# A change to a kernel

A Trainium2 kernel in raw Bass. Each change is traced through the code before it is run; then its result is given, and at the end why.

## The inputs

From the reference program:

~~~python
kernel_name = 'mk_xattn_seq_d1_seqx_r4_36b155'
~~~

The reference program's inputs, by name, type and shape:

~~~text
x: float32 [1, 2048, 256]
ctx_768: float32 [1, 1601, 192]
L0_xattn_Wq1: float32 [256, 1024]
L0_xattn_Wk1: float32 [256, 1024]
L0_xattn_Wv1: float32 [256, 1024]
L0_xattn_Wo1: float32 [1024, 256]
L0_xattn_bo1: float32 [256]
L0_xattn_Wq2: float32 [256, 1024]
L0_xattn_Wk2: float32 [192, 1024]
L0_xattn_Wv2: float32 [192, 1024]
L0_xattn_Wo2: float32 [1024, 256]
L0_xattn_bo2: float32 [256]
L0_xattn_Wp: float32 [256, 2048]
L0_xattn_bp: float32 [2048]
L0_xattn_Wf: float32 [1024, 256]
L0_xattn_bf: float32 [256]
L0_xattn_g1: float32 [256]
L0_xattn_b1: float32 [256]
L0_xattn_g2: float32 [256]
L0_xattn_b2: float32 [256]
L0_xattn_g3: float32 [256]
L0_xattn_b3: float32 [256]
~~~

## The kernel

This version passes the check below. Parts that the changes do not touch are left out, as marked.

~~~python
from contextlib import ExitStack
import concourse.bass as bass
from concourse import mybir
FP32 = mybir.dt.float32
FP32R = mybir.dt.float32r
ALU = mybir.AluOpType
ACT = mybir.ActivationFunctionType
AX = mybir.AxisListType
P = 128
HALF = P // 2
BANK = 512
TOKENS, DIM, CTX_TOKENS, CTX_DIM = 2048, 256, 1601, 192
HEADS, HEAD_DIM = 16, 64
INNER = HEADS * HEAD_DIM
FF = 1024
EPS = 1e-5
SCALE = HEAD_DIM ** -0.5
DIM_TILES = DIM // P
TOKEN_TILES = TOKENS // P
CHUNKS = TOKENS // BANK
PAIRS = HEADS // 2
UNITS = PAIRS * CHUNKS
PERIOD = 2 * CHUNKS
Q_TILES = BANK // P
MAX_TILES = 2 * Q_TILES * 4
RING = 4
CTX_TILES = -(-CTX_TOKENS // P)
CTX_LAST = CTX_TOKENS - (CTX_TILES - 1) * P
FF_TILES = FF // P
class Unit:
    def __init__(self, layer, u, i=None):
        self.layer, self.u, self.i = layer, u, i
# ... lines 33 to 46 left out
    def at(self, value, per_period):
        return value if self.i is None else self.i * per_period + value
    def norm(self, half):
        if self.i is None:
            return {(0, 30, 0): (1, 0), (0, 31, 0): (1, 1), (1, 0, 0): (1, 2), (1, 0, 1): (1, 3),
                    (1, 30, 0): (2, 0), (1, 31, 0): (2, 1), (1, 31, 1): (2, 2), (1, 32, 0): (2, 3),
                    }.get((self.layer, self.u, half))
def units(eng, layer):
    yield Unit(layer, 0)
    loops = (UNITS - 1) // PERIOD
    with eng.Fori(0, loops) as i:
        for u in range(1, PERIOD + 1):
            yield Unit(layer, u, i)
    for u in range(1 + loops * PERIOD, UNITS):
        yield Unit(layer, u)
class Attention:
    def __init__(self, layer, keys, key_chunks, max_chunks, key_rows, slots, recip_steps, max_steps, dve_adds,
                 norm_slots=None, norm_recip_steps=None):
        self.layer, self.keys = layer, keys
# ... lines 66 to 77 left out
    def jobs_at(self, unit, t):
        names = []
        for slot, name in self.norm_slots if unit.norm(1) else self.slots:
            if slot == t:
                if name in ("q", "row0", "row1") and not unit.has_next:
                    continue
                if name in ("kv0", "kv1"):
# ... lines 85 to 94 left out
    def recips_at(self, unit, t):
        steps = self.norm_recip_steps if unit.norm(1) else self.recip_steps
        return 0 if unit.first else steps.count(t)
    def added(self, unit, t):
        return unit.at(unit.u * self.adds + max(t, 1), PERIOD * self.adds)
FIRST_JOBS = ["k0", "k1", "k2", "k3", "q", "v0", "v1", "v2", "v3", "row0", "row1"]
LAST_JOBS = ["sum", "y0", "y1", "ln0", "ln1"]
class Jobs:
    def __init__(self, layers):
        order = [(0, -1, name) for name in FIRST_JOBS]
        for A in layers:
            for u in range(UNITS):
                for t in range(A.steps):
                    order += [(A.layer, u, name) for name in A.jobs_at(Unit(A.layer, u), t)]
        order += [(1, UNITS, name) for name in LAST_JOBS]
        self.numbers = {job: n for n, job in enumerate(order)}
        self.per_period = [self.numbers[l, PERIOD + 1, "q"] - self.numbers[l, 1, "q"] for l in range(2)]
        self.splits = {job: sum(1 for j in order[:n] if j[2][0] in "qk") for n, job in enumerate(order)}
    def number(self, unit, name):
        return unit.at(self.numbers[unit.layer, unit.u, name], self.per_period[unit.layer])
    def taken(self, unit, name, back=0):
        n = self.numbers[unit.layer, unit.u, name] - back
        return n % 2, unit.at(n // 2 + 1, self.per_period[unit.layer] // 2)
    def split(self, unit, name):
        return unit.at(self.splits[unit.layer, unit.u, name], PERIOD + 8)
    def last_turned(self, unit, half):
        turns = [n + 1 for job, n in self.numbers.items() if job[2] in ("ln1", "ln3")]
        number = self.numbers[unit.layer, unit.u, f"ln{2 * half}"]
        return max(n for n in turns if n <= number)
    def sums_read(self, unit):
        per_period = self.per_period[unit.layer]
        if unit.i is None:
            layer, u = (unit.layer, unit.u - 1) if unit.u > 0 else (0, UNITS - 1)
            return self.numbers[layer, u, "sum"] + 1
        if unit.u > 1:
            return unit.at(self.numbers[unit.layer, unit.u - 1, "sum"] + 1, per_period)
        return unit.at(self.numbers[unit.layer, PERIOD, "sum"] + 1 - per_period, per_period)
def wait(eng, sem, value):
    if not isinstance(value, int) or value > 0:
        eng.wait_ge(sem, value)
def xattn_block(nc, x, ctx_768, Wq1, Wk1, Wv1, Wo1, bo1, Wq2, Wk2, Wv2, Wo2, bo2, Wp, bp, Wf, bf,
                g1, b1, g2, b2, g3, b3, out):
    self_attn = Attention(
        0, TOKENS, [(BANK * j, BANK) for j in range(4)], [(BANK * j, BANK) for j in range(4)], [P, P],
        [(0, "q"), (1, "kv0"), (5, "kv1"), (7, "ln0"), (7, "ln1"), (8, "row0"), (8, "sum"), (13, "row1"),
         (14, "y0"), (15, "y1")],
        [9, 10, 12, 13],
        [0, 0, 2, 3, 3, 3, 3, 3, 3, 3, 3, 3, 3, 0, 0, 0], [])
    width = -(-CTX_TOKENS // 8) * 2
    cross_attn = Attention(
        1, CTX_TOKENS, [(BANK * j, min(BANK, CTX_TOKENS - BANK * j)) for j in range(4)],
        [(min(j * (width - 2), CTX_TOKENS - width), width) for j in range(4)], [P, CTX_DIM - P],
        [(0, "q"), (1, "kv0"), (2, "kv1"), (7, "ln0"), (7, "ln1"), (8, "row0"), (8, "sum"), (11, "row1"),
         (12, "y0"), (12, "y1")],
        [9, 10, 10, 11],
        [0, 0, 3, 4, 4, 4, 4, 4, 4, 4, 1, 0, 0], [],
        [(0, "q"), (2, "kv0"), (3, "sum"), (7, "ln0"), (7, "ln1"), (8, "y0"), (9, "y1"), (10, "row0"),
         (11, "row1"), (12, "kv1"), (12, "ln2"), (12, "ln3")],
        [4, 5, 5, 6])
    assert cross_attn.max_chunks[-1][0] + width == CTX_TOKENS
    layers = [self_attn, cross_attn]
    jobs = Jobs(layers)
    x_dram = x.rearrange("b (t p) d -> p (b t) d", p=P)
    out_dram = out.rearrange("b (t p) d -> p (b t) d", p=P)
    ctx_rows = ctx_768.rearrange("b t d -> (b t) d")
    wq_dram = [w.rearrange("(c p) n -> p c n", p=P) for w in (Wq1, Wq2)]
    wo_dram = [w.rearrange("(r p) n -> p r n", p=P) for w in (Wo1, Wo2)]
    ctx = ExitStack()
    with ctx:
        def sb(name, shape, dtype=FP32, stack=ctx):
            return stack.enter_context(nc.sbuf_tensor(name, shape, dtype))
        def sem(name):
            return ctx.enter_context(nc.semaphore(name))
        x_sb = sb("x_sb", [P, TOKEN_TILES, DIM])
        xn_t = sb("xn_t", [P, DIM_TILES, TOKENS])
        ctx_t = sb("ctx_t", [P, 2, CTX_TOKENS])
        q_hi = [[sb(f"q_hi{b}{a}", [P, BANK], FP32R) for a in range(2)] for b in range(2)]
        q_lo = [[sb(f"q_lo{b}{a}", [HALF + 1, BANK], FP32R) for a in range(2)] for b in range(2)]
        v_sb = sb("v_sb", [P, 2, TOKEN_TILES, P])
        probs = sb("probs", [P, RING, 2, BANK])
        sums = sb("sums", [P, 2, 2, BANK])
        w_q = [[sb(f"w_q{l}{b}", [P, DIM_TILES, P]) for b in range(2)] for l in range(2)]
        w_k = [[sb(f"w_k{l}{b}", [P, DIM_TILES, P]) for b in range(2)] for l in range(2)]
        w_v = [[sb(f"w_v{l}{b}", [P, DIM_TILES, P]) for b in range(2)] for l in range(2)]
        w_o = [[sb(f"w_o{l}{b}", [P, DIM]) for b in range(2)] for l in range(2)]
        o_raw = sb("o_raw", [P, 2, BANK])
        o_norm = sb("o_norm", [P, BANK])
        sum_recip = sb("sum_recip", [P, BANK])
        part_max = sb("part_max", [P, 2 * Q_TILES, 4])
        query_max = sb("query_max", [P, 2 * Q_TILES])
        max_rows = [sb(f"max_rows{a}", [Q_TILES, P], FP32R) for a in range(2)]
        ident = sb("ident", [P, P])
        ones = sb("ones", [P, P])
        one_row = sb("one_row", [1, BANK])
        eps_col = sb("eps_col", [P, 1])
        gains = sb("gains", [P, 3, DIM_TILES])
        shifts = sb("shifts", [P, 3, DIM_TILES])
        bias_b = sb("bias_b", [P, 3, DIM])
        bp_sb = sb("bp_sb", [P, 2 * FF_TILES])
        norm_stage = sb("norm_stage", [P, Q_TILES, DIM])
        stats = sb("stats", [P, TOKEN_TILES, 6])
        moments = sb("moments", [P, TOKEN_TILES, 2])
        std = sb("std", [P, TOKEN_TILES])
        rstd = sb("rstd", [P, TOKEN_TILES])
        attn_memory = ExitStack()
        k_hi_lo, k_hi_one = [], []
        for b in range(2):
            k_hi_lo.append([sb(f"k_hi_lo{b}{a}", [P, TOKENS], FP32R, attn_memory) for a in range(2)])
            k_hi_one.append([sb(f"k_hi_one{b}{a}", [HALF + 1, TOKENS], FP32R, attn_memory) for a in range(2)])
        attn_memory.close()
        w_p = sb("w_p", [P, DIM_TILES, 2 * FF])
        w_f = sb("w_f", [P, FF_TILES, DIM])
        gelu_sb = sb("gelu_sb", [P, 4, BANK])
        hidden = sb("hidden", [P, FF_TILES, BANK])
        xn_stage = probs[:, :, :, :].rearrange("p r a n -> p (r a n)").rearrange("p (t d) -> p t d", d=DIM)
        v_place = v_sb[:, 1, :, :].rearrange("p t n -> p (t n)")
        norm_place = norm_stage[:, :, :].rearrange("p t d -> p (t d)")
        STAGED = TOKENS // CTX_DIM
        ctx_stage = [place[:, 0:n * CTX_DIM].rearrange("p (t d) -> p t d", d=CTX_DIM)
                     for place, n in ((v_place, STAGED), (norm_place, CTX_TILES - STAGED))]
        def ctx_tile(t):
            return ctx_stage[t // STAGED][:, t % STAGED, :]
        def bank(name):
            return ctx.enter_context(nc.psum_tensor(name, [P, BANK], FP32))
        score_banks = [bank(f"scores{n}") for n in range(2)]
        max_banks = [bank(f"max_scores{n}") for n in range(3)]
        out_bank = bank("attn_out")
        work_banks = [bank(f"work{n}") for n in range(2)]
        four_banks = work_banks + score_banks
        ff_banks = max_banks + [out_bank]
        x_loaded = [sem(f"x_loaded{g}") for g in range(4)]
        ctx_loaded = sem("ctx_loaded")
        vec_loaded = sem("vec_loaded")
        ff_loaded = sem("ff_loaded")
        qkv_loaded = [[sem(f"qkv_loaded{l}{b}") for b in range(2)] for l in range(2)]
        wo_loaded = [[sem(f"wo_loaded{l}{b}") for b in range(2)] for l in range(2)]
        consts_set = sem("consts_set")
        ident_zeroed = sem("ident_zeroed")
        ident_ready = sem("ident_ready")
        key_ones = sem("key_ones")
        stats_done = sem("stats_done")
        moments_done = sem("moments_done")
        std_done = sem("std_done")
        rstd_done = sem("rstd_done")
        normalised = sem("normalised")
        xn_turned = sem("xn_turned")
        xn_ready = sem("xn_ready")
        ctx_turned = sem("ctx_turned")
        ctx_ready = sem("ctx_ready")
        bias_added = sem("bias_added")
        scores_ready = [sem(f"scores_ready{l}") for l in range(2)]
        probs_ready = [sem(f"probs_ready{l}") for l in range(2)]
        values_used = [sem(f"values_used{l}") for l in range(2)]
        max_tile_ready = sem("max_tile_ready")
        max_tile_taken = sem("max_tile_taken")
        head_max_ready = sem("head_max_ready")
        work_ready = sem("work_ready")
        work_taken = [sem(f"work_taken{n}") for n in range(2)]
        queries_doubled = sem("queries_doubled")
        keys_doubled = sem("keys_doubled")
        rows_placed = [sem(f"rows_placed{a}") for a in range(2)]
        hi_ready = sem("hi_ready")
        sums_added = [sem(f"sums_added{l}") for l in range(2)]
        out_copied = sem("out_copied")
        out_normed = sem("out_normed")
        gate_ready = sem("gate_ready")
        up_ready = sem("up_ready")
        gelu_done = sem("gelu_done")
        hidden_done = sem("hidden_done")
        down_ready = sem("down_ready")
        result_ready = sem("result_ready")
        out_stored = sem("out_stored")
        QKV_DMAS = [3, 5]
        def job_bank(unit, name):
            number = jobs.numbers[unit.layer, unit.u, name]
            return four_banks[number % 4] if unit.u < 0 and name[0] != "r" else work_banks[number % 2]
        def wait_taken(eng, unit, name, back=0):
            parity, value = jobs.taken(unit, name, back)
            wait(eng, work_taken[parity], value)
        def taken(unit, name):
            return work_taken[jobs.taken(unit, name)[0]]
        block = ctx.enter_context(nc.Block())
        @block.sync
        def _(sp):
            def load_qkv(l, b, cols):
                s = qkv_loaded[l][b]
                sp.dma_start(w_q[l][b][:, :, :], wq_dram[l][:, :, cols]).then_inc(s, 16)
                for w, dram in ((w_k, (Wk1, Wk2)[l]), (w_v, (Wv1, Wv2)[l])):
                    if l == 0:
                        sp.dma_start(w[l][b][:, :, :],
                                     dram.rearrange("(c p) n -> p c n", p=P)[:, :, cols]).then_inc(s, 16)
                    else:
                        for c, rows in enumerate(cross_attn.key_rows):
                            sp.dma_start(w[l][b][0:rows, c, :], dram[c * P:c * P + rows, cols]).then_inc(s, 16)
            for g in range(4):
                sp.dma_start(x_sb[:, 4 * g:4 * g + 4, :], x_dram[:, 4 * g:4 * g + 4, :]).then_inc(x_loaded[g], 16)
            for n, (g, b) in enumerate(((g1, b1), (g2, b2), (g3, b3))):
                sp.dma_start(gains[:, n, :], g.rearrange("(c p) -> p c", p=P), allow_slow_non_contiguous=True).then_inc(vec_loaded, 16)
                sp.dma_start(shifts[:, n, :], b.rearrange("(c p) -> p c", p=P), allow_slow_non_contiguous=True).then_inc(vec_loaded, 16)
            for n, b in enumerate((bo1, bo2, bf)):
                sp.dma_start(bias_b[:, n, :], b.partition_broadcast(P)).then_inc(vec_loaded, 16)
            sp.dma_start(bp_sb[:, :], bp.rearrange("(f p) -> p f", p=P), allow_slow_non_contiguous=True).then_inc(vec_loaded, 16)
            load_qkv(0, 0, slice(0, P))
            whole = CTX_TILES - 1
            for part, first, last in ((0, 0, STAGED), (1, STAGED, whole)):
                sp.dma_start(ctx_stage[part][:, 0:last - first, :],
                             ctx_rows[first * P:last * P, :].rearrange("(t p) d -> p t d", p=P)).then_inc(ctx_loaded, 16)
            sp.dma_start(ctx_tile(whole)[0:CTX_LAST, :], ctx_rows[whole * P:CTX_TOKENS, :]).then_inc(ctx_loaded, 16)
            sp.wait_ge(consts_set, 1)
            for b in range(2):
                for a in range(2):
                    for n in range(TOKENS // BANK):
                        sp.dma_start(k_hi_one[b][a][HALF:HALF + 1, n * BANK:(n + 1) * BANK].bitcast(FP32),
                                     one_row[:, :]).then_inc(key_ones, 16)
            load_qkv(0, 1, slice(P, 2 * P))
            for l in range(2):
                for b in range(2):
                    sp.dma_start(w_o[l][b][:, :], wo_dram[l][:, b, :]).then_inc(wo_loaded[l][b], 16)
            for b in range(2):
                load_qkv(1, b, slice(b * P, b * P + P))
            def attention(l, A):
                def job(unit, name):
                    nxt = unit.next
                    if name == "q":
                        sp.wait_ge(hi_ready, jobs.split(unit, name) + 1)
                        for a in range(2):
                            q = q_hi[nxt % 2][a]
                            sp.dma_start(q[HALF:P, :].bitcast(FP32), q[0:HALF, :].bitcast(FP32)).then_inc(queries_doubled, 16)
                    elif name[0] == "k":
                        sp.wait_ge(hi_ready, jobs.split(unit, name) + 1)
                        start, width = layers[unit.next_pair_layer].key_chunks[int(name[1])]
                        b = unit.next_pair % 2
                        for a in range(2):
                            sp.dma_start(k_hi_one[b][a][0:HALF, start:start + width].bitcast(FP32),
                                         k_hi_lo[b][a][0:HALF, start:start + width].bitcast(FP32)).then_inc(keys_doubled, 16)
                    elif name[:3] == "row":
                        a = int(name[3])
                        wait_taken(sp, unit, name)
                        for i in range(Q_TILES):
                            sp.dma_start(q_lo[nxt % 2][a][HALF:HALF + 1, i * P:(i + 1) * P].bitcast(FP32),
                                         max_rows[a][i:i + 1, :].bitcast(FP32)).then_inc(rows_placed[a], 16)
                if l == 0:
                    for name in FIRST_JOBS:
                        job(Unit(0, -1), name)
                for unit in units(sp, l):
                    if l == 1 and unit.u == UNITS - CHUNKS:
                        sp.wait_ge(scores_ready[1], 2 * unit.u * A.steps)
                        sp.dma_start(w_p[:, :, :], Wp.rearrange("(c p) n -> p c n", p=P)).then_inc(ff_loaded, 16)
                        sp.dma_start(w_f[:, :, :], Wf.rearrange("(f p) n -> p f n", p=P)).then_inc(ff_loaded, 16)
                    for t in range(A.steps):
                        for name in A.jobs_at(unit, t):
                            job(unit, name)
                            if name == "q" and unit.chunk == 2 and unit.u // CHUNKS + 2 < PAIRS:
                                sp.wait_ge(work_ready, jobs.number(unit, "q") + 1)
                                b = unit.pair_parity
                                load_qkv(l, b, bass.ds(unit.at((unit.u // CHUNKS + 2) * P, 2 * P), P))
                            if name == "y1" and unit.chunk == 0 and CHUNKS <= unit.u < UNITS - CHUNKS:
                                sp.wait_ge(work_ready, jobs.number(unit, "y1") + 1)
                                pair = unit.u // CHUNKS + 1
                                sp.dma_start(w_o[l][pair % 2][:, :], wo_dram[l][:, bass.ds(unit.at(pair, 2), 1), :]
                                             .rearrange("p r n -> p (r n)")).then_inc(wo_loaded[l][pair % 2], 16)
            for l, A in enumerate(layers):
                attention(l, A)
            with sp.Fori(0, CHUNKS) as q:
                sp.wait_ge(result_ready, q * 2 + 2)
                sp.dma_start(out_dram[:, bass.ds(q * 4, 4), :], x_sb[:, bass.ds(q * 4, 4), :]).then_inc(out_stored, 16)
            sp.wait_ge(out_stored, 16 * CHUNKS)
        @block.gpsimd
        def _(pool):
            nc.gpsimd.memset(ident[:, :], 0.0).then_inc(ident_zeroed, 1)
            pool.wait_ge(ident_zeroed, 1)
            nc.gpsimd.affine_select(out=ident[:, :], in_=ident[:, :], compare_op=ALU.not_equal, fill=1.0,
                                    base=0, pattern=[[-1, P]], channel_multiplier=1).then_inc(ident_ready, 1)
            def attention(l, A):
                for unit in units(pool, l):
                    for s in range(1, A.steps):
                        if s in A.dve_adds:
                            continue
                        rows = A.tile_keys[s]
                        acc = sums[0:rows, unit.parity, :, :]
                        first = probs[0:rows, unit.u * A.steps % RING, :, :] if s == 1 else acc
                        if s == 1 and not unit.first:
                            pool.wait_ge(work_ready, jobs.sums_read(unit))
                        if s > 1:
                            pool.wait_ge(sums_added[l], A.added(unit, s - 1))
                        pool.wait_ge(probs_ready[l], unit.at(2 * (unit.u * A.steps + s) + 2, 2 * PERIOD * A.steps))
                        nc.gpsimd.tensor_tensor(acc, first, probs[0:rows, (unit.u * A.steps + s) % RING, :, :],
                                                ALU.add).then_inc(sums_added[l], 1)
            attention(0, self_attn)
            attention(1, cross_attn)
        @block.tensor
        def _(pe):
            def turn_tokens(g):
                for c in range(DIM_TILES):
                    k = 2 * g + c
                    wait(pe, xn_ready, k - 3)
                    for j in range(4):
                        pe.wait_ge(normalised, 4 * g + j + 1)
                        last = nc.tensor.transpose(ff_banks[k % 4][:, j * P:(j + 1) * P],
                                                   xn_stage[:, 4 * g + j, c * P:(c + 1) * P], ident[:, :])
                    last.then_inc(xn_turned, 1)
            def turn_context(k):
                g, c = k // 2, k % 2
                rows = cross_attn.key_rows[c]
                wait(pe, ctx_ready, k)
                for t in range(4 * g, min(4 * g + 4, CTX_TILES)):
                    m = cross_attn.tile_keys[t]
                    last = nc.tensor.transpose(out_bank[0:rows, (t - 4 * g) * P:(t - 4 * g) * P + m],
                                               ctx_tile(t)[0:m, c * P:c * P + rows], ident[0:m, 0:m])
                last.then_inc(ctx_turned, 1)
            def attention(l, A):
                def scores(unit, t):
                    m = A.tile_keys[t]
                    cols = slice(t * P, t * P + m)
                    for a in range(2):
                        k_both, k_one = k_hi_lo[unit.pair_parity][a], k_hi_one[unit.pair_parity][a]
                        dst = score_banks[a][0:m, :]
                        if l == 1 and unit.u == 0 and t == 0:
                            pe.wait_ge(probs_ready[0], 2 * (UNITS * self_attn.steps - 1) + a + 1)
                        elif not (unit.first and t == 0):
                            pe.wait_ge(probs_ready[l], unit.at(2 * (unit.u * A.steps + t - 1) + a + 1,
                                                               2 * PERIOD * A.steps))
                        nc.tensor.matmul(dst, k_both[:, cols], q_hi[unit.parity][a][:, :], start=True, stop=False)
                        if t == 0:
                            pe.wait_ge(rows_placed[a], unit.at(64 * (unit.overall + 1), 64 * PERIOD))
                            if unit.chunk == 0 and a == 0:
                                pe.wait_ge(keys_doubled, unit.at(128 * (unit.overall // CHUNKS + 1), 256))
                        nc.tensor.matmul(dst, k_one[:, cols], q_lo[unit.parity][a][:, :],
                                         start=False, stop=True).then_inc(scores_ready[l], 1)
                        yield
                def weighted_values(unit, t):
                    m = A.tile_keys[t]
                    slot = (unit.u * A.steps + t) % RING
                    pe.wait_ge(probs_ready[l], unit.at(2 * (unit.u * A.steps + t) + 2, 2 * PERIOD * A.steps))
                    if t == 0 and not unit.first:
                        pe.wait_ge(out_copied, unit.at(unit.overall, PERIOD))
                        if unit.chunk == 0:
                            before = Unit(l, unit.u - 1, unit.i) if unit.u > 0 else Unit(0, UNITS - 1)
                            wait_taken(pe, before, "v3")
                    for a in range(2):
                        last = nc.tensor.matmul(out_bank[a * HALF:(a + 1) * HALF, :],
                                                v_sb[0:m, unit.pair_parity, t, a * HALF:(a + 1) * HALF],
                                                probs[0:m, slot, a, :], start=(t == 0), stop=(t == A.steps - 1))
                    last.then_inc(values_used[l], 1)
                def max_tile(unit, n):
                    nxt = unit.next
                    a, i, kc = n // 16, n // 4 % 4, n % 4
                    start, width = layers[unit.next_layer].max_chunks[kc]
                    dst = max_banks[n % 3][:, 0:width]
                    last_in_bank = n - 3 if n > 2 else MAX_TILES - 1 - (MAX_TILES - 1 - n) % 3 - MAX_TILES
                    if not (unit.u == -1 and n < 3):
                        pe.wait_ge(max_tile_taken, unit.at(MAX_TILES * (unit.overall + 1) + last_in_bank + 1, PERIOD * MAX_TILES))
                    if n == 0:
                        wait_taken(pe, unit, "q")
                        pe.wait_ge(queries_doubled, unit.at(32 * (unit.overall + 2), 32 * PERIOD))
                    nc.tensor.matmul(dst, q_hi[nxt % 2][a][:, i * P:(i + 1) * P],
                                     k_hi_lo[(nxt // CHUNKS) % 2][a][:, start:start + width],
                                     start=True, stop=True).then_inc(max_tile_ready, 1)
                def job(unit, name):
                    work = job_bank(unit, name)
                    wait_taken(pe, unit, name, 4 if unit.u < 0 and name[0] in "kq" else 2)
                    nxt, pair = unit.next, unit.next_pair
                    B = layers[unit.next_pair_layer]
                    src = (xn_t, ctx_t)[B.layer]
                    if name == "q":
                        chunk = nxt % CHUNKS
                        for c in range(DIM_TILES):
                            last = nc.tensor.matmul(work[:, :], w_q[unit.next_layer][(nxt // CHUNKS) % 2][:, c, :],
                                                    xn_t[:, c, chunk * BANK:(chunk + 1) * BANK],
                                                    start=(c == 0), stop=(c == DIM_TILES - 1))
                    elif name[0] == "k":
                        if name == "k0":
                            pe.wait_ge(qkv_loaded[B.layer][pair % 2],
                                       unit.at(16 * QKV_DMAS[B.layer] * (pair // 2 + 1), 16 * QKV_DMAS[B.layer]))
                        start, width = B.key_chunks[int(name[1])]
                        for c, rows in enumerate(B.key_rows):
                            last = nc.tensor.matmul(work[:, 0:width], w_k[B.layer][pair % 2][0:rows, c, :],
                                                    src[0:rows, c, start:start + width],
                                                    start=(c == 0), stop=(c == DIM_TILES - 1))
                    elif name[0] == "v":
                        for t in range(4 * int(name[1]), min(4 * int(name[1]) + 4, B.steps)):
                            m = B.tile_keys[t]
                            for c, rows in enumerate(B.key_rows):
                                last = nc.tensor.matmul(work[0:m, (t % 4) * P:(t % 4 + 1) * P],
                                                        src[0:rows, c, t * P:t * P + m],
                                                        w_v[B.layer][pair % 2][0:rows, c, :],
                                                        start=(c == 0), stop=(c == DIM_TILES - 1))
                    elif name == "sum":
                        if unit.prev_layer == l:
                            pe.wait_ge(sums_added[l], unit.at(unit.u * A.adds, PERIOD * A.adds))
                        else:
                            pe.wait_ge(sums_added[0], UNITS * self_attn.adds)
                        prev = (unit.u - 1) % 2
                        for a in range(2):
                            last = nc.tensor.matmul(work[a * HALF:(a + 1) * HALF, :], ones[:, 0:HALF],
                                                    sums[:, prev, a, :], start=True, stop=True)
                    elif name[0] == "y":
                        prev_pair = unit.prev_pair
                        if name == "y0":
                            pe.wait_ge(out_normed, unit.at(unit.overall, PERIOD))
                            if (unit.u - 1) % CHUNKS == 0:
                                pe.wait_ge(wo_loaded[l][prev_pair % 2], unit.at(16 * (prev_pair // 2 + 1), 16))
                        for k in range(2):
                            i = 2 * int(name[1]) + k
                            last = nc.tensor.matmul(work[:, k * DIM:(k + 1) * DIM], o_norm[:, i * P:(i + 1) * P],
                                                    w_o[unit.prev_layer][prev_pair % 2][:, :], start=True, stop=True)
                    elif name[:2] == "ln":
                        norm, chunk = unit.norm(int(name[2]) // 2)
                        c = int(name[2]) % 2
                        pe.wait_ge(normalised, TOKEN_TILES * norm + 4 * chunk + 4)
                        for j in range(Q_TILES):
                            last = nc.tensor.transpose(work[:, j * P:(j + 1) * P],
                                                       norm_stage[:, j, c * P:(c + 1) * P], ident[:, :])
                    else:
                        a = int(name[3])
                        pe.wait_ge(head_max_ready, unit.at(2 * (unit.overall + 1) + a + 1, 2 * PERIOD))
                        last = nc.tensor.transpose(work[0:Q_TILES, 0:P],
                                                   query_max[:, a * Q_TILES:(a + 1) * Q_TILES], ident[:, :])
                    last.then_inc(work_ready, 1)
                if l == 0:
                    before = Unit(0, -1)
                    pe.wait_ge(ident_ready, 1)
                    for g in range(CHUNKS):
                        turn_tokens(g)
                        if g > 0:
                            pe.wait_ge(xn_ready, 2 * g)
                            job(before, f"k{g - 1}")
                    pe.wait_ge(xn_ready, 8)
                    job(before, "k3")
                    job(before, "q")
                    pe.wait_ge(ctx_loaded, 48)
                    for n in range(MAX_TILES):
                        max_tile(before, n)
                        if n % 4 == 3 and n < 16:
                            job(before, f"v{n // 4}")
                        if n % 2 == 1 and n >= 16:
                            turn_context((n - 16) // 2)
                        if n == 19:
                            job(before, "row0")
                    job(before, "row1")
                    pe.wait_ge(consts_set, 1)
                    pe.wait_ge(key_ones, 16 * 4 * CHUNKS)
                    pe.wait_ge(ctx_ready, 8)
                for unit in units(pe, l):
                    for t in range(A.steps):
# ... lines 540 to 547 left out
                        elif unit.u > 0:
                            weighted_values(Unit(l, unit.u - 1, unit.i), A.steps - 1)
                        for n in tiles:
                            max_tile(unit, n)
# ... lines 552 to 554 left out
            job = attention(1, cross_attn)
            after = Unit(1, UNITS)
            job(after, "sum")
            pe.wait_ge(ff_loaded, 32)
# ... lines 559 to 561 left out
            def feed_forward(q):
                for f in range(FF_TILES):
# ... lines 564 to 567 left out
                    for dst, col, s in ((gate, FF + f * P, gate_ready), (up, f * P, up_ready)):
                        for c in range(DIM_TILES):
                            last = nc.tensor.matmul(dst[:, :], w_p[:, c, col:col + P],
                                                    xn_t[:, c, bass.ds(q * BANK, BANK)],
                                                    start=(c == 0), stop=(c == DIM_TILES - 1))
                        last.then_inc(s, 1)
# ... lines 574 to 590 left out
        def _(act):
            def std_of(n, g):
                act.wait_ge(moments_done, TOKEN_TILES * n + 4 * g + 4)
                nc.scalar.activation(std[:, 4 * g:4 * g + 4], moments[:, 4 * g:4 * g + 4, 1], ACT.Sqrt,
                                     bias=eps_col[:, :]).then_inc(std_done, 1)
            def take_norm(n, g, c, bank, done):
                nc.scalar.activation(xn_t[:, c, g * BANK:(g + 1) * BANK], bank[:, :], ACT.Identity,
                                     bias=shifts[:, n, c:c + 1], scale=gains[:, n, c:c + 1]).then_inc(done, 1)
            def take_first_norm(g):
                for c in range(DIM_TILES):
                    k = 2 * g + c
                    act.wait_ge(xn_turned, k + 1)
                    take_norm(0, g, c, ff_banks[k % 4], xn_ready)
            def take_context(k):
                g, c = k // 2, k % 2
                rows, width = cross_attn.key_rows[c], min(BANK, CTX_TOKENS - g * BANK)
                act.wait_ge(ctx_turned, k + 1)
                nc.scalar.copy(ctx_t[0:rows, c, g * BANK:g * BANK + width],
                               out_bank[0:rows, 0:width]).then_inc(ctx_ready, 1)
            def attention(l, A):
                def exp(unit, t):
                    m = A.tile_keys[t]
                    slot = (unit.u * A.steps + t) % RING
                    for a in range(2):
                        act.wait_ge(scores_ready[l], unit.at(2 * (unit.u * A.steps + t) + a + 1,
                                                             2 * PERIOD * A.steps))
                        if a == 0 and not (unit.first and t < RING):
# ... lines 618 to 620 left out
                            else:
                                B = layers[unit.prev_layer]
                                prev = Unit(B.layer, (unit.u - 1) % UNITS, unit.i)
                                act.wait_ge(values_used[B.layer], prev.at(prev.u * B.steps + B.steps + t - RING + 1,
                                                                          PERIOD * B.steps))
# ... lines 626 to 629 left out
                def job(unit, name):
                    if name[0] not in "qkvrl":
                        return
                    act.wait_ge(work_ready, jobs.number(unit, name) + 1)
                    work = job_bank(unit, name)
                    nxt, pair_parity = unit.next, unit.next_pair % 2
                    B = layers[unit.next_pair_layer]
                    if name == "q":
                        for a in range(2):
                            src = work[a * HALF:(a + 1) * HALF, :]
                            last = nc.scalar.copy(q_hi[nxt % 2][a][0:HALF, :], src)
                        last.then_inc(hi_ready, 1)
                    elif name[0] == "k":
                        start, width = B.key_chunks[int(name[1])]
                        for a in range(2):
                            src = work[a * HALF:(a + 1) * HALF, 0:width]
                            last = nc.scalar.copy(k_hi_lo[pair_parity][a][0:HALF, start:start + width], src)
                        last.then_inc(hi_ready, 1)
                    elif name[0] == "v":
                        t0 = 4 * int(name[1])
                        tiles = min(4, B.steps - t0)
                        m = B.tile_keys[t0]
                        nc.scalar.copy(v_sb[0:m, pair_parity, t0:t0 + tiles, :],
                                       work[0:m, 0:tiles * P].rearrange("p (t n) -> p t n", n=P)
                                       ).then_inc(taken(unit, name), 1)
                    elif name[:2] == "ln":
                        norm, chunk = unit.norm(int(name[2]) // 2)
                        take_norm(norm, chunk, int(name[2]) % 2, work, taken(unit, name))
                    else:
                        nc.scalar.mul(max_rows[int(name[3])][:, :], work[0:Q_TILES, 0:P],
                                      -1.0).then_inc(taken(unit, name), 1)
                def copy_out(unit):
                    if unit.prev_layer == l:
                        act.wait_ge(values_used[l], unit.at(unit.u * A.steps, PERIOD * A.steps))
                    else:
                        act.wait_ge(values_used[0], UNITS * self_attn.steps)
                    nc.scalar.copy(o_raw[:, (unit.u - 1) % 2, :], out_bank[:, :]).then_inc(out_copied, 1)
                if l == 0:
                    before = Unit(0, -1)
                    act.wait_ge(consts_set, 1)
                    for g in range(3):
                        std_of(0, g)
# ... lines 672 to 674 left out
                    for g in range(1, CHUNKS):
                        take_first_norm(g)
                        job(before, f"k{g - 1}")
                    for name in ("k3", "q", "v0", "v1", "v2", "v3"):
                        job(before, name)
                    take_context(0)
                    take_context(1)
                    job(before, "row0")
                    for k in range(2, 8):
                        take_context(k)
                    job(before, "row1")
                for unit in units(act, l):
                    for t in range(A.steps):
# ... lines 688 to 697 left out
            job, copy_out = attention(1, cross_attn)
            after = Unit(1, UNITS)
            copy_out(after)
            def gelu(q):
                for f in range(FF_TILES):
                    if isinstance(q, int) and f == 3:
                        std_of(*after.norm(0))
                    if isinstance(q, int) and f == 5:
                        job(after, "ln0")
                        job(after, "ln1")
                    wait(act, gate_ready, q * FF_TILES + (f + 1))
                    wait(act, hidden_done, q * FF_TILES + (f - 1))
                    nc.scalar.activation(gelu_sb[:, f % 2, :], ff_banks[2 * (f % 2)][:, :], ACT.Gelu,
                                         bias=bp_sb[:, FF_TILES + f:FF_TILES + f + 1]).then_inc(gelu_done, 1)
# ... lines 712 to 715 left out
        def _(dve):
            nc.vector.memset(ones[:, :], 1.0)
            nc.vector.memset(one_row[:, :], 1.0)
            nc.vector.memset(eps_col[:, :], EPS).then_inc(consts_set, 1)
            def token_stats(n, g):
                for t in range(4 * g, 4 * g + 4):
                    nc.vector.bn_stats(stats[:, t, :], x_sb[:, t, :]).then_inc(stats_done, 1)
                for t in range(4 * g, 4 * g + 4):
                    dve.wait_ge(stats_done, TOKEN_TILES * n + t + 1)
                    nc.vector.bn_aggr(moments[:, t, :], stats[:, t, :]).then_inc(moments_done, 1)
            def normalise(n, g, stage):
                dve.wait_ge(std_done, 4 * n + g + 1)
                nc.vector.reciprocal(rstd[:, 4 * g:4 * g + 4], std[:, 4 * g:4 * g + 4]).then_inc(rstd_done, 1)
                dve.wait_ge(rstd_done, 4 * n + g + 1)
                for j in range(4):
                    t = 4 * g + j
                    nc.vector.tensor_scalar(stage[:, j, :], x_sb[:, t, :], moments[:, t, 0:1],
                                            rstd[:, t:t + 1], ALU.subtract, ALU.mult).then_inc(normalised, 1)
            def add_bias(n, g):
                dve.wait_ge(normalised, TOKEN_TILES * n + 4 * g + 4)
                rows = x_sb[:, 4 * g:4 * g + 4, :]
                nc.vector.tensor_tensor(rows, rows, bias_b[:, n:n + 1, :].to_broadcast([P, 4, DIM]),
                                        ALU.add).then_inc(bias_added, 1)
            def first_norm():
                for g in range(CHUNKS + 1):
                    if g < CHUNKS:
                        dve.wait_ge(x_loaded[g], 16)
                        token_stats(0, g)
                    if g > 0:
                        normalise(0, g - 1, xn_stage[:, 4 * g - 4:4 * g, :])
            def later_stats(unit, half):
                n, g = unit.norm(half)
                from_unit = unit if half == 1 or unit.u == UNITS else Unit(*((unit.layer, unit.u - 1) if unit.u > 0
                                                                             else (0, UNITS - 1)))
                wait_taken(dve, from_unit, "y1")
                token_stats(n, g)
            def later_norm(unit, half):
                n, g = unit.norm(half)
                if (n, g) != (1, 0):
                    dve.wait_ge(work_ready, jobs.last_turned(unit, half))
                normalise(n, g, norm_stage)
                add_bias(n, g)
            def attention(l, A):
                def take_max(unit, n):
                    nxt = unit.overall + 1
                    a, j, kc = n // 16, n // 4, n % 4
                    width = layers[unit.next_layer].max_chunks[kc][1]
                    dve.wait_ge(max_tile_ready, unit.at(MAX_TILES * nxt + n + 1, PERIOD * MAX_TILES))
                    nc.vector.tensor_reduce(part_max[:, j, kc:kc + 1], max_banks[n % 3][:, 0:width], AX.X,
                                            ALU.max).then_inc(max_tile_taken, 1)
                    if n % 16 == 15:
                        dve.wait_ge(max_tile_taken, unit.at(MAX_TILES * nxt + n + 1, PERIOD * MAX_TILES))
                        heads = slice(a * Q_TILES, (a + 1) * Q_TILES)
                        nc.vector.tensor_reduce(query_max[:, heads], part_max[:, heads, :], AX.X,
                                                ALU.max).then_inc(head_max_ready, 1)
                def add_probs(unit, s):
                    rows = A.tile_keys[s]
                    acc = sums[0:rows, unit.parity, :, :]
                    dve.wait_ge(probs_ready[l], unit.at(2 * (unit.u * A.steps + s) + 2, 2 * PERIOD * A.steps))
                    dve.wait_ge(sums_added[l], A.added(unit, s - 1))
                    nc.vector.tensor_tensor(acc, acc, probs[0:rows, (unit.u * A.steps + s) % RING, :, :],
                                            ALU.add).then_inc(sums_added[l], 1)
                def job(unit, name):
                    nxt = unit.next
                    work = job_bank(unit, name)
                    if name[0] in "qk":
                        pair_parity = unit.next_pair % 2
                        dve.wait_ge(hi_ready, jobs.split(unit, name) + 1)
                        for a in range(2):
                            if name == "q":
                                hi = q_hi[nxt % 2][a][0:HALF, :]
                                lo, width = q_lo[nxt % 2][a][0:HALF, :], BANK
                            else:
                                start, width = layers[unit.next_pair_layer].key_chunks[int(name[1])]
                                both = k_hi_lo[pair_parity][a]
                                hi, lo = both[0:HALF, start:start + width], both[HALF:P, start:start + width]
                            last = nc.vector.tensor_tensor(lo, work[a * HALF:(a + 1) * HALF, 0:width],
                                                           hi.bitcast(FP32), ALU.subtract)
                        last.then_inc(taken(unit, name), 1)
                    elif name == "sum":
                        dve.wait_ge(work_ready, jobs.number(unit, name) + 1)
                        for part in range(4):
                            cols = slice(part * P, (part + 1) * P)
                            last = nc.vector.reciprocal(sum_recip[:, cols], work[:, cols])
                            if part < 3:
                                yield
                        last.then_inc(taken(unit, name), 1)
                        wait_taken(dve, unit, name)
                        dve.wait_ge(out_copied, unit.at(unit.overall, PERIOD))
                        nc.vector.tensor_tensor(o_norm[:, :], o_raw[:, (unit.u - 1) % 2, :], sum_recip[:, :],
                                                ALU.mult).then_inc(out_normed, 1)
                    elif name[0] == "y":
                        t = 4 * ((unit.u - 1) % CHUNKS) + 2 * int(name[1])
                        rows = x_sb[:, t:t + 2, :]
                        dve.wait_ge(work_ready, jobs.number(unit, name) + 1)
                        nc.vector.tensor_tensor(rows, rows, work[:, :].rearrange("p (t d) -> p t d", d=DIM),
                                                ALU.add).then_inc(taken(unit, name), 1)
                def finish(parts):
                    for _ in parts:
                        pass
                if l == 0:
                    before = Unit(0, -1)
                    for name in ("k0", "k1", "k2", "k3", "q"):
                        finish(job(before, name))
                    for n in range(MAX_TILES):
# ... lines 821 to 857 left out
            job = attention(1, cross_attn)
            after = Unit(1, UNITS)
            for _ in job(after, "sum"):
                pass
# ... lines 862 to 885 left out
_PREFIX = "L0_xattn_"
_NAMES = ["Wq1", "Wk1", "Wv1", "Wo1", "bo1", "Wq2", "Wk2", "Wv2", "Wo2", "bo2", "Wp", "bp", "Wf", "bf",
          "g1", "b1", "g2", "b2", "g3", "b3"]
_INS = ["x", "ctx_768"] + [_PREFIX + n for n in _NAMES]
def kernel(**inputs):
# ... lines 891 to 896 left out
    for name in _INS:
        a = _np.ascontiguousarray(inputs[name])
        arrays[f"in_{name}_dram"] = a
        args.append(nc.dram_tensor(f"in_{name}_dram", a.shape, _mybir.dt.from_np(a.dtype), kind="ExternalInput").ap())
    out = nc.dram_tensor("out_dram", (1, TOKENS, DIM), _mybir.dt.float32, kind="ExternalOutput").ap()
# ... lines 902 to 905 left out
~~~

## The check

Each version is built for the chip and then run in the instruction-level simulator with its race detector on. The run must end, and the outputs must be finite and agree with the reference within bounds. A version can fail by a data race, a semaphore race, a deadlock, NaN or inf, wrong values, a read of memory that it has not written, or a refusal by the build. The simulator fills memory that was never written with NaN and refuses most reads of bytes that still belong to an earlier tile. The race detector takes semaphore waits and drains, with what follows from them, as order. Queue order serves between TensorE's matmuls and transposes, except in the row-tile case below; on another engine it does not order a compute instruction's write after an earlier compute instruction's read, whatever the distance. It also counts as data races, when nothing orders them, two engines on one PSUM bank and 32-partition quadrant, reads included; two matmuls from different row tiles of one tiling mode into one bank and quadrant; and two Pool instructions in which different Q7 cores both read or both write the same 16 partitions, the cores being counted from each operand's start partition. A wait on an engine's compute instruction covers its earlier compute instructions. Most reads of SBUF or PSUM bytes last written under another tensor's name are refused, padding included.

## Change 1, to the kernel above

~~~diff
--- before.py
+++ after.py
@@ -300,18 +300,6 @@
                 sp.dma_start(ctx_stage[part][:, 0:last - first, :],
                              ctx_rows[first * P:last * P, :].rearrange("(t p) d -> p t d", p=P)).then_inc(ctx_loaded, 16)
             sp.dma_start(ctx_tile(whole)[0:CTX_LAST, :], ctx_rows[whole * P:CTX_TOKENS, :]).then_inc(ctx_loaded, 16)
-            sp.wait_ge(consts_set, 1)
-            for b in range(2):
-                for a in range(2):
-                    for n in range(TOKENS // BANK):
-                        sp.dma_start(k_hi_one[b][a][HALF:HALF + 1, n * BANK:(n + 1) * BANK].bitcast(FP32),
-                                     one_row[:, :]).then_inc(key_ones, 16)
-            load_qkv(0, 1, slice(P, 2 * P))
-            for l in range(2):
-                for b in range(2):
-                    sp.dma_start(w_o[l][b][:, :], wo_dram[l][:, b, :]).then_inc(wo_loaded[l][b], 16)
-            for b in range(2):
-                load_qkv(1, b, slice(b * P, b * P + P))
             def attention(l, A):
                 def job(unit, name):
                     nxt = unit.next
@@ -334,8 +322,22 @@
                             sp.dma_start(q_lo[nxt % 2][a][HALF:HALF + 1, i * P:(i + 1) * P].bitcast(FP32),
                                          max_rows[a][i:i + 1, :].bitcast(FP32)).then_inc(rows_placed[a], 16)
                 if l == 0:
-                    for name in FIRST_JOBS:
+                    for name in ("k0", "k1", "k2", "k3", "q"):
                         job(Unit(0, -1), name)
+                    sp.wait_ge(consts_set, 1)
+                    for b in range(2):
+                        for a in range(2):
+                            for n in range(TOKENS // BANK):
+                                sp.dma_start(k_hi_one[b][a][HALF:HALF + 1, n * BANK:(n + 1) * BANK].bitcast(FP32),
+                                             one_row[:, :]).then_inc(key_ones, 16)
+                    for name in ("row0", "row1"):
+                        job(Unit(0, -1), name)
+                    load_qkv(0, 1, slice(P, 2 * P))
+                    for layer in range(2):
+                        for b in range(2):
+                            sp.dma_start(w_o[layer][b][:, :], wo_dram[layer][:, b, :]).then_inc(wo_loaded[layer][b], 16)
+                    for b in range(2):
+                        load_qkv(1, b, slice(b * P, b * P + P))
                 for unit in units(sp, l):
                     if l == 1 and unit.u == UNITS - CHUNKS:
                         sp.wait_ge(scores_ready[1], 2 * unit.u * A.steps)
~~~

### Trace

1. The diff, hunk by hunk.
   - Hunk 1 removes from the SP prologue: `sp.wait_ge(consts_set, 1)`, sixteen DMAs from `one_row` into row 64 of `k_hi_one[b][a]` (`key_ones`), `load_qkv(0, 1, ...)`, four `w_o` loads (`wo_loaded`), and `load_qkv(1, b, ...)` for both b.
   - Hunk 2a, inside `attention` under `if l == 0`, replaces the loop over `FIRST_JOBS` by k0 to k3 and q.
   - Hunk 2b puts the `consts_set` wait and the sixteen `key_ones` DMAs next.
   - Hunk 2c runs row0 and row1, then the weight loads, with `layer` as the loop variable.

2. Hunk 2a: are any jobs lost? `FIRST_JOBS` is k0..k3, q, v0..v3, row0, row1. The SP `job` has branches for "q", "k" and "row" only, so v0..v3 issued nothing. The job numbers come from `Jobs`, which still walks the whole `FIRST_JOBS`: k0..k3 are 0..3, q is 4, row0 is 9, row1 is 10. The order of SP jobs among themselves is unchanged.

3. Which order did the removed `consts_set` wait give to k0..q, which now precede it? Those jobs read `k_hi_lo` and `q_hi`, written by ScalarE copies, and wait on `hi_ready` at `jobs.split + 1`: 1, 2, 3, 4 for the keys and 5 for q. None of them reads `one_row`, `ones` or `eps_col`. The sixteen DMAs that read `one_row` still follow the wait. VectorE sets it on the third memset, and a wait on an engine's instruction covers the earlier ones, so the `one_row` memset is ordered.

4. Can SP block at k0..q because a load they need now comes later? The PE's k0 waits on `qkv_loaded[0][0]` with 16*3*(0+1) = 48; `load_qkv(0, 0, ...)` remains in the prologue with three DMAs, so 48 arrives. The x, vector and context loads also remain ahead. PE k1..k3 and q need only `work_taken` values and `xn_ready`. ScalarE raises `hi_ready` five times, VectorE subtracts lo and raises `work_taken`. Nothing printed in that chain waits on `key_ones`, `wo_loaded` or another `qkv_loaded`. ScalarE lines 672 to 674 and VectorE lines 821 to 857 are left out; they cannot be checked, and the printed chain stands without them.

5. Can the PE wait for `key_ones` before SP reaches it? The line is `pe.wait_ge(key_ones, 16 * 4 * CHUNKS)`, that is 256. The DMAs are 2*2*4 = 16, each adding 16, total 256. It stands after `job(before, "row1")`. SP issues the sixteen once `hi_ready` is 5 and `consts_set` is 1, before either row job, so the value arrives independently of rows.

6. The max phase needs SP's q job: `max_tile(before, 0)` waits `queries_doubled` at 32*(-1+2) = 32. q issues two DMAs of 16 ahead of the `key_ones` group, so 32 is met. The max tiles then run with VectorE's reductions; row0 is transposed after n = 19 and row1 after n = 31. At row0 SP sits in `wait_taken`: number 9, parity 1, value 9//2+1 = 5. Odd jobs k1, k3, v0, v2, row0 give five. For row1, number 10, parity 0, value 6: k0, k2, q, v1, v3, row1 give six. ScalarE performs both row jobs, with six of its eight context copies between and the other two before row0, fed by `ctx_loaded` at 48 from three prologue DMAs. None of these engines needs the weight loads that now stand behind SP's row waits.

7. Do the late loads come before their first waits can starve SP? `qkv_loaded[0][1]` is first awaited by PE's k0 for pair 1, inside the unit loop; `wo_loaded[0][0]` at 16 first by a y0. SP issues all of these right after row1, before entering its own `units` loop and without waiting on the unit loop. PE may idle a little at such a wait, but SP is not waiting on PE there. No cycle forms.

8. Scores of unit 0: the first waits are `rows_placed[a]` at 64 and `keys_doubled` at 128. Row a issues four DMAs of 16 = 64; k0..k3 issue 4*2*16 = 128. Both totals are as before.

9. Is row 64 of `k_hi_one` now written concurrently with anything? `keys_doubled` DMAs write partitions 0:64, `key_ones` writes 64:65; the bytes are disjoint whichever DMA lands first. The Trainium skill's DMA page says two DMAs on one queue are unordered, so disjointness, not the queue, is what matters. The first matmul reading 65 rows of `k_one` follows the PE's 256 wait. For `k_hi_one[1]` too, the wait covers all sixteen. The later `w_f` load onto aliased space stands behind SP's wait on `scores_ready[1]`, which follows that PE wait.

10. Do reloads collide with the delayed initial loads or share semaphores unsafely? The reload at u = 2 (pair 2, slot 0) touches `qkv_loaded[0][0]`, whose initial load was consumed. At u = 6, pair 3 goes to slot 1; SP waits `work_ready` past that unit's q, and PE earlier waited `qkv_loaded[0][1]` at 48 for pair 1's k0, so the delayed writes have landed. For `w_o[0][0]`, the reload at u = 4 waits `work_ready` for y1, after PE took `wo_loaded[0][0]` at 16 in y0 of unit 1. For layer 1, the PE's k0 for each of pairs 0 and 1 waits at 16*5 = 80 before a slot is reloaded, and its y0 of unit 1 waits for `w_o[1][0]` likewise. The initial load of each slot still precedes its reload on SP, so thresholds keep their meaning.

11. Python scope: could the new loops clobber names? The `w_o` loop uses `layer`, so attention's `l` stays 0 for `load_qkv(l, b, ...)` and `job`. `a`, `b`, `n` become locals of `attention`; `job` assigns its own `a` and `b`, and the later `b = unit.pair_parity` is assigned before use. `load_qkv` is defined earlier in the same block. The block runs for l = 0 only, so nothing is issued twice.

12. Operands: every moved DMA has the same source, destination and count as before, so legality and space do not change. Destinations `w_q`, `w_k`, `w_v`, `w_o` are printed with no other writer before their loads, and their readers wait on the matching semaphore.

13. Weighing: the riskiest moved access is the `k_hi_one` row 64 fill, closed by `pe.wait_ge(key_ones, 16 * 4 * CHUNKS)` before any scores matmul. The riskiest new dependency is the weight loads behind row1, closed because row0 and row1 need no such load. The forecast is a pass, with a small remainder for the left-out lines.

Verdict before the run: it passes the check (chance of passing: 95 in 100).

### Result

The version passed the check.

## Why change 1 passed

A near version deadlocked:

~~~text
DeadlockException: Deadlock detected!
simulate(): machine quiescent with 55 timeline(s) still parked — deadlock:
  core 0 I-12843: parked on SemWait { wait: SyncWait { sync_type: semaphore, id: 129, ant_name: Some("scores_ready0"), wait_mode: sem_ge_imm, wait_value: Some(7), wait_reg: None }, receive_overhead_ns: 8 }
  core 0 I-132: parked on SemWait { wait: SyncWait { sync_type: semaphore, id: 145, ant_name: Some("hi_ready"), wait_mode: sem_ge_imm, wait_value: Some(70), wait_reg: None }, receive_overhead_ns: 0 }
[cut]
~~~

From that version to this one:

~~~diff
--- before.py
+++ after.py
@@ -334,7 +334,7 @@
                         job(Unit(0, -1), name)
                     load_qkv(0, 1, slice(P, 2 * P))
-                    for l in range(2):
+                    for layer in range(2):
                         for b in range(2):
-                            sp.dma_start(w_o[l][b][:, :], wo_dram[l][:, b, :]).then_inc(wo_loaded[l][b], 16)
+                            sp.dma_start(w_o[layer][b][:, :], wo_dram[layer][:, b, :]).then_inc(wo_loaded[layer][b], 16)
                     for b in range(2):
                         load_qkv(1, b, slice(b * P, b * P + P))
~~~

The rule comes from the code and Python scoping: `attention(l, A)` uses its parameter `l` after the moved block, in `for unit in units(sp, l)`, `load_qkv(l, b, ...)` and the `wo_loaded[l]` reload. The moved `w_o` loop once ran outside that function; inside, a loop variable named `l` would rebind the parameter. `for layer in range(2)` keeps `l` at 0.

The near version used `for l in range(2)`, leaving `l` at 1, so the first call walked layer-1 units with `self_attn`. Its first q waits on `hi_ready` at `jobs.split(unit, name) + 1`. Before layer 1 there are 5 first-job splits, 32 q jobs and 8*4 = 32 k jobs, 69 in all, so the wait is for 70: exactly the parked `hi_ready` wait. The k and q counts rest partly on `jobs_at`, but agree with the message.

The other wait, `scores_ready0` at 7, is 2*3+0+1: `exp` of unit 0, step 3, head 0. Likely the PE was stuck at `max_tile`, which needs `queries_doubled` at 64 from the q DMAs that SP never issued; the printed part of the message does not name that wait.

The moved fills stay ordered by `pe.wait_ge(key_ones, 16 * 4 * CHUNKS)`, 256 = 16 DMAs of 16.

On a chip. No chip run of this version is shown, and a pass in the simulator leaves that open.

The trace in hindsight. The forecast was right. Step 11 decided it: it noticed that the `w_o` loop uses `layer`, so `l` stays 0, and the near version's deadlock is the direct test of that point. It named `load_qkv(l, b, ...)` and `job` as the uses of `l`; SP's `job` does not read `l`, and the use that failed, `units(sp, l)`, it did not name. Steps 5, 6 and 8 hold on recount: 256, 32, 5 and 6, 64 and 128. Step 4 left lines 672 to 674 and 821 to 857 unchecked, and step 10's k0 timing rests on the partly omitted `jobs_at`; the pass settles both for the simulator. The closing step named the `k_hi_one` fill as riskiest, while the near failure lay in the loop variable.

To carry over. When a block of loads is moved into a function that is called per layer, check each loop variable against the function's parameters and against every later use of those names, including the semaphore thresholds computed from them.
